# A change to a kernel

A Trainium2 kernel in Tile. Each change is traced through the code before it is run; then its result is given, and at the end why.

## The inputs

From the reference program:

~~~python
kernel_name = 'mk_cond_resid_d1_seqx_r2_696c7f'
~~~

The reference program's inputs, by name, type and shape:

~~~text
x: float32 [4, 1024, 512]
cond_256: float32 [4, 128]
L0_cond_Wq: float32 [512, 512]
L0_cond_Wk: float32 [512, 512]
L0_cond_Wv: float32 [512, 512]
L0_cond_Wo: float32 [512, 512]
L0_cond_g1w: float32 [512, 128]
L0_cond_g1b: float32 [512]
L0_cond_b1w: float32 [512, 128]
L0_cond_b1b: float32 [512]
L0_cond_g2w: float32 [512, 128]
L0_cond_g2b: float32 [512]
L0_cond_b2w: float32 [512, 128]
L0_cond_b2b: float32 [512]
L0_cond_gate_w: float32 [2048, 512]
L0_cond_hid_w: float32 [2048, 512]
L0_cond_out_w: float32 [512, 2048]
~~~

## The kernel

This version passes the check below.

~~~python
import math
from collections import deque
from contextlib import ExitStack
import concourse.bass as bass
import concourse.tile as tile
from concourse import mybir
from concourse.masks import make_identity
from concourse._compat import with_exitstack
F32 = mybir.dt.float32
BF16 = mybir.dt.bfloat16
AF = mybir.ActivationFunctionType
ALU = mybir.AluOpType
AX = mybir.AxisListType
PSUM = bass.MemoryType.PSUM
P = 128
NB = 512
EPS = 1e-6
N_HEADS = 16
@with_exitstack
def tile_cond_transformer_block(
    ctx: ExitStack,
    tc: tile.TileContext,
    x: bass.AP,
    cond_t: bass.AP,
    mod_w: bass.AP,
    mod_b: bass.AP,
    kq_w: bass.AP,
    vo_w: bass.AP,
    gh_w: bass.AP,
    out_w: bass.AP,
    out: bass.AP,
):
    nc = tc.nc
    NBLK, _, C, _ = x.shape
    B = cond_t.shape[1]
    D = C * P
    NF = gh_w.shape[0]
    QB = NBLK // B
    L = QB * NB
    KT = L // P
    QT = NB // P
    DH = D // N_HEADS
    HG = P // DH
    FG = 4
    SCALE = 1.0 / math.sqrt(DH)
    const = ctx.enter_context(tc.tile_pool(name="const", bufs=1))
    sb = ctx.enter_context(tc.tile_pool(name="sb", bufs=1))
    ps_sc = ctx.enter_context(tc.tile_pool(name="ps_sc", bufs=1, space=PSUM))
    ps_av = ctx.enter_context(tc.tile_pool(name="ps_av", bufs=1, space=PSUM))
    ps = ctx.enter_context(tc.tile_pool(name="ps", bufs=3, space=PSUM))
    ident = const.tile([P, P], BF16, tag="ident", name="ident")
    make_identity(nc, ident)
    ones_bf = const.tile([P, P], BF16, tag="ones_bf", name="ones_bf")
    nc.vector.memset(ones_bf, 1.0)
    ones_mean = const.tile([P, P], F32, tag="ones_mean", name="ones_mean")
    nc.vector.memset(ones_mean, 1.0 / D)
    ones_sum = const.tile([P, DH], F32, tag="ones_sum", name="ones_sum")
    nc.vector.memset(ones_sum, 1.0)
    eps = const.tile([P, 1], F32, tag="eps", name="eps")
    nc.vector.memset(eps, EPS)
    split = [const.tile([P, QT, HG, DH], BF16, tag=f"split{i}", name=f"split{i}") for i in range(2)]
    for t in split:
        nc.vector.memset(t, 0.0)
    mod = const.tile([P, 4 * C, B], F32, tag="mod", name="mod")
    wo = const.tile([P, C, D], F32, tag="wo", name="wo")
    condT = const.tile([P, B], F32, tag="condT", name="condT")
    modb = const.tile([P, 4 * C], F32, tag="modb", name="modb")
    modw = sb.tile([P, 4 * D], F32, tag="x2", name="modw", bufs=2)
    nc.scalar.dma_start(out=condT, in_=cond_t)
    nc.scalar.dma_start(out=modb, in_=mod_b)
    nc.scalar.dma_start(out=modw, in_=mod_w)
    columns = [P]
    def mm(dst, w, moving, start: bool, stop: bool):
        n = columns[0]
        for k in range(0, P, n):
            nc.tensor.matmul(dst[k : k + n, :], w[:, k : k + n], moving, start=start, stop=stop)
    y, kq, wkq, v, wv = {}, {}, {}, {}, {}
    oT, x2, res, mT, avs = {}, {}, {}, {}, {}
    av, acc, probs, maxes, h, fw, ow = {}, {}, {}, {}, {}, {}, {}
    def norm(which: int, b: int, dst, tag: str):
        total = None
        for c in range(C):
            sq = sb.tile([P, NB], F32, tag="t", name=f"sq{tag}_{c}", bufs=3)
            nc.scalar.activation(sq, dst[:, c, :], AF.Square)
            if total is None:
                total = sb.tile([P, NB], F32, tag="tot", name=f"tot{tag}", bufs=1)
                first = sq
            elif c == 1:
                nc.gpsimd.tensor_tensor(total, first, sq, ALU.add)
            else:
                nc.gpsimd.tensor_tensor(total, total, sq, ALU.add)
        pm = ps.tile([P, NB], F32, tag="w", name=f"pm{tag}")
        nc.tensor.matmul(pm, ones_mean, total, start=True, stop=True)
        inv = sb.tile([P, NB], F32, tag="v", name=f"inv{tag}", bufs=3)
        nc.scalar.activation(inv, pm, AF.Sqrt, bias=eps)
        nc.vector.reciprocal(inv, inv)
        for c in range(C):
            nc.gpsimd.tensor_tensor(dst[:, c, :], dst[:, c, :], inv, ALU.mult)
            nc.scalar.activation(
                dst[:, c, :],
                dst[:, c, :],
                AF.Identity,
                bias=mod[:, (2 * which + 1) * C + c, b : b + 1],
                scale=mod[:, 2 * which * C + c, b : b + 1],
            )
    def load_y(b: int):
        for half in range(QB):
            t = sb.tile([P, C, NB], F32, tag="y", name=f"y{b}_{half}", bufs=2)
            nc.sync.dma_start(out=t, in_=x[b * QB + half])
            y[b, half] = t
    def load_kq(b: int, hg: int):
        t = sb.tile([P, 2, C, P], F32, tag="wkq", name=f"wkq{b}_{hg}", bufs=2)
        nc.sync.dma_start(out=t, in_=kq_w[hg])
        wkq[b, hg] = t
    def load_v(b: int):
        t = sb.tile([P, C, D], F32, tag="wv", name=f"wv{b}", bufs=1)
        nc.sync.dma_start(out=t, in_=vo_w[0])
        wv[b] = t
    def project_kq(b: int, hg: int, which: int, half: int):
        if (which, half) == (0, 0):
            kq[b, hg] = sb.tile([P, 2, L], F32, tag=f"kq{hg}", name=f"kq{b}_{hg}")
        pp = ps.tile([P, NB], F32, tag="w", name=f"pkq{b}_{hg}_{which}_{half}")
        for c in range(C):
            mm(pp, wkq[b, hg][:, which, c, :], y[b, half][:, c, :], start=(c == 0), stop=(c == C - 1))
        dst = kq[b, hg][:, which, half * NB : (half + 1) * NB]
        nc.scalar.activation(dst, pp, AF.Copy, scale=SCALE if which else 1.0)
    def project_v(b: int, kt: int):
        half, col = divmod(kt * P, NB)
        pp = ps.tile([P, NB], F32, tag="w", name=f"pv{b}_{kt}")
        for c in range(C):
            mm(pp, y[b, half][:, c, col : col + P], wv[b][:, c, :], start=(c == 0), stop=(c == C - 1))
        v[b, kt] = sb.tile([P, D], F32, tag=f"v{kt}", name=f"v{b}_{kt}")
        nc.scalar.copy(v[b, kt], pp)
    def maxima(s: int, i: int):
        n, hg = divmod(s, C)
        b, qb = divmod(n, QB)
        qt, kh = divmod(i, L // NB)
        if i == 0:
            maxes[s] = sb.tile([P, L // NB, QT, HG], F32, tag="maxes", name=f"maxes{s}", bufs=2)
        t = kq[b, hg]
        sc = ps_sc.tile([P, HG, NB], F32, tag="sc", name=f"s{s}_{i}")
        col = qb * NB + qt * P
        for j in range(HG):
            rows = slice(j * DH, (j + 1) * DH)
            nc.tensor.matmul(
                sc[:, j, :], t[rows, 1, col : col + P], t[rows, 0, kh * NB : (kh + 1) * NB], start=True, stop=True
            )
        nc.vector.tensor_reduce(maxes[s][:, kh, qt, :], sc, AX.X, ALU.max)
    def shifts(s: int):
        m = maxes.pop(s)
        top = m[:, 0, :, :]
        for kh in range(1, L // NB):
            nc.vector.tensor_tensor(top, top, m[:, kh, :, :], ALU.max)
        parts = split[s % 2]
        for i in range(3):
            nc.vector.tensor_scalar_mul(parts[:, :, :, i], top, -1.0)
            if i < 2:
                nc.vector.tensor_tensor(top, top, parts[:, :, :, i], ALU.add)
    def shifts_T(s: int):
        parts = split[s % 2]
        pt = ps.tile([P, QT, P], BF16, tag="w", name=f"pt{s}")
        for qt in range(QT):
            nc.tensor.transpose(pt[:, qt, :], parts[:, qt, :, :].rearrange("p h d -> p (h d)"), ident)
        mT[s] = sb.tile([P, NB], BF16, tag="mT", name=f"mT{s}", bufs=2)
        nc.scalar.copy(mT[s], pt.rearrange("p a b -> p (a b)"))
    def exponentials(s: int, kt: int):
        n, hg = divmod(s, C)
        b, qb = divmod(n, QB)
        t = kq[b, hg]
        sc = ps_sc.tile([P, HG, NB], F32, tag="sc", name=f"e{s}_{kt}")
        for j in range(HG):
            rows = slice(j * DH, (j + 1) * DH)
            nc.tensor.matmul(
                sc[:, j, :],
                t[rows, 0, kt * P : (kt + 1) * P],
                t[rows, 1, qb * NB : (qb + 1) * NB],
                start=True,
                stop=False,
            )
        for j in range(HG):
            rows = slice(j * DH, j * DH + 3)
            nc.tensor.matmul(sc[:, j, :], ones_bf[rows, :], mT[s][rows, :], start=False, stop=True)
        p = sb.tile([P, HG, NB], F32, tag="prob", name=f"prob{s}_{kt}", bufs=2)
        nc.scalar.activation(p, sc, AF.Exp)
        probs[s, kt] = p
        if kt == 1:
            acc[s] = sb.tile([P, HG, NB], F32, tag="acc", name=f"acc{s}")
            nc.vector.tensor_tensor(acc[s], probs[s, 0], p, ALU.add)
        elif kt > 1:
            nc.vector.tensor_tensor(acc[s], acc[s], p, ALU.add)
    def weighted(s: int, kt: int):
        n, hg = divmod(s, C)
        b = n // QB
        if kt == 0:
            av[s] = ps_av.tile([P, NB], F32, tag="av", name=f"av{s}")
        p = probs[s, kt]
        for j in range(HG):
            head = hg * HG + j
            nc.tensor.matmul(
                av[s][j * DH : (j + 1) * DH, :],
                v[b, kt][:, head * DH : (head + 1) * DH],
                p[:, j, :],
                start=(kt == 0),
                stop=(kt == KT - 1),
            )
    def normalize(s: int):
        n, hg = divmod(s, C)
        raw = sb.tile([P, NB], F32, tag="v", name=f"avs{s}", bufs=3)
        nc.scalar.copy(raw, av.pop(s))
        total = ps.tile([P, NB], F32, tag="w", name=f"sum{s}")
        a = acc.pop(s)
        for j in range(HG):
            nc.tensor.matmul(total[j * DH : (j + 1) * DH, :], ones_sum, a[:, j, :], start=True, stop=True)
        rec = sb.tile([P, NB], F32, tag="v", name=f"rec{s}", bufs=3)
        nc.vector.reciprocal(rec, total)
        oT[n, hg] = sb.tile([P, NB], F32, tag=f"oT{hg}", name=f"oT{s}")
        nc.gpsimd.tensor_tensor(oT[n, hg], raw, rec, ALU.mult)
    def load_res(n: int):
        res[n] = sb.tile([P, C, NB], F32, tag="res", name=f"res{n}", bufs=2)
        nc.sync.dma_start(out=res[n], in_=x[n])
    def project_out(n: int, d: int):
        if d == 0:
            x2[n] = sb.tile([P, C, NB], F32, tag="x2", name=f"x2_{n}", bufs=2)
        pp = ps.tile([P, NB], F32, tag="w", name=f"po{n}_{d}")
        for c in range(C):
            mm(pp, wo[:, c, d * P : (d + 1) * P], oT[n, c], start=(c == 0), stop=(c == C - 1))
        nc.vector.tensor_tensor(x2[n][:, d, :], pp, res[n][:, d, :], ALU.add)
        nc.gpsimd.tensor_tensor(res[n][:, d, :], res[n][:, d, :], x2[n][:, d, :], ALU.add)
    def load_f(n: int, f: int):
        t = sb.tile([P, 2, C, P], F32, tag="fw", name=f"fw{n}_{f}", bufs=2)
        nc.sync.dma_start(out=t, in_=gh_w[f])
        fw[n, f] = t
        t = sb.tile([P, D], F32, tag="ow", name=f"ow{n}_{f}", bufs=FG + 1)
        nc.sync.dma_start(out=t, in_=out_w[f])
        ow[n, f] = t
    gate = {}
    def hidden(n: int, f: int, a: int):
        if a == 0:
            load_f(n, f)
        pp = ps.tile([P, NB], F32, tag="w", name=f"ph{n}_{f}_{a}")
        for c in range(C):
            mm(pp, fw[n, f][:, a, c, :], x2[n][:, c, :], start=(c == 0), stop=(c == C - 1))
        if a == 0:
            t = sb.tile([P, NB], F32, tag="t", name=f"t{n}_{f}", bufs=3)
            nc.scalar.activation(t, pp, AF.Tanh, scale=0.5)
            h[n, f] = sb.tile([P, NB], F32, tag="h", name=f"h{n}_{f}", bufs=FG + 1)
            nc.vector.scalar_tensor_tensor(h[n, f], t, 1.0, pp, ALU.add, ALU.mult)
        else:
            nc.vector.tensor_tensor(h[n, f], pp, h[n, f], ALU.mult)
    def contract(n: int, g: int, d: int):
        pp = ps.tile([P, NB], F32, tag="w", name=f"pc{n}_{g}_{d}")
        for k in range(FG):
            f = g * FG + k
            mm(pp, ow[n, f][:, d * P : (d + 1) * P], h[n, f], start=(k == 0), stop=(k == FG - 1))
        r = res[n][:, d, :]
        nc.vector.scalar_tensor_tensor(r, pp, 0.5, r, ALU.mult, ALU.add)
        if g == NF // FG - 1:
            nc.sync.dma_start(out=out[n][:, d, :], in_=r)
    NS = NBLK * C
    pinned = {}
    queue = deque()
    def pin(g, fn, *a):
        pinned.setdefault(g, []).append((fn, a))
    for b in range(B):
        g0 = b * QB * C * KT
        if b:
            pin(g0 - 24, load_y, b)
            pin(g0 - 20, lambda b=b: norm(0, b, y[b, 0], f"a{b}_0"))
            pin(g0 - 16, lambda b=b: norm(0, b, y[b, 1], f"a{b}_1"))
        for hg in range(C):
            if (b, hg) > (0, 0):
                pin(max(0, g0 + hg * KT - 10), load_kq, b, hg)
                for k in range(4):
                    pin(g0 + hg * KT - 6 + k, project_kq, b, hg, k // 2, k % 2)
        if b:
            pin(g0 - 4, load_v, b)
        for kt in range(KT):
            pin(g0 + kt + 4, project_v, b, kt)
    for n in range(NBLK):
        g0 = (n + 1) * C * KT
        pin(g0 - 8, load_res, n)
        for d in range(C):
            queue.append((g0 + 9, 1, project_out, (n, d)))
        queue.append((g0 + 10, 0, lambda n: norm(1, n // QB, x2[n], f"f{n}"), (n,)))
        for g in range(NF // FG):
            for k in range(FG):
                for a in range(2):
                    queue.append((g0 + 12, 1, hidden, (n, g * FG + k, a)))
            for d in range(C):
                queue.append((g0 + 12, 1, contract, (n, g, d)))
    def pump(g: int, chains: int):
        while queue and queue[0][0] <= g and (chains > 0 or queue[0][1] == 0):
            _, size, fn, a = queue.popleft()
            fn(*a)
            chains -= size
    with tc.manual_schedule(engines={mybir.EngineType.PE}):
        load_y(0)
        load_kq(0, 0)
        pm = ps.tile([P, 4 * C, B], F32, tag="w", name="pmod")
        for j in range(4 * C):
            nc.tensor.matmul(pm[:, j, :], modw[:, j * P : (j + 1) * P], condT, start=True, stop=True)
        nc.vector.tensor_tensor(mod, pm, modb.unsqueeze(2).to_broadcast([P, 4 * C, B]), ALU.add)
        for half in range(QB):
            norm(0, 0, y[0, half], f"a0_{half}")
        for k in range(4):
            project_kq(0, 0, k // 2, k % 2)
        load_v(0)
        nc.sync.dma_start(out=wo, in_=vo_w[1])
        last = NS * KT + KT
        for g in range(last + 1):
            todo = pinned.pop(g, [])
            n_pin = sum(fn in (project_kq, project_v) for fn, _ in todo)
            if g < NS * KT:
                maxima(*divmod(g, KT))
                if g % KT == KT - 1:
                    shifts(g // KT)
            if g >= KT + 1:
                s, kt = divmod(g - KT - 1, KT)
                weighted(s, kt)
                columns[0] = DH
            for fn, a in todo:
                fn(*a)
            pump(g, 1 - n_pin)
            columns[0] = P
            if g >= KT + 1 and kt == KT - 1:
                normalize(s)
            if KT <= g < NS * KT + KT:
                s, kt = divmod(g - KT, KT)
                if kt == 0:
                    shifts_T(s)
                exponentials(s, kt)
            pump(g, 1)
        pump(1 << 30, 1 << 30)
    assert not queue and not pinned, (len(queue), sorted(pinned))
def kernel(**inputs):
    import numpy as np
    import concourse.bacc as bacc
    from concourse.bass_utils import run_bass_kernel_spmd
    given = {k.removeprefix("L0_cond_"): np.asarray(a) for k, a in inputs.items()}
    x = given["x"]
    B, L, D = x.shape
    C = D // P
    NF = given["gate_w"].shape[0] // P
    NBLK = B * L // NB
    norms = ("g1", "b1", "g2", "b2")
    def inputs_first(w):
        return w.reshape(-1, P, C, P).transpose(0, 3, 2, 1)
    arrays = {
        "x": x.reshape(NBLK, NB, C, P).transpose(0, 3, 2, 1),
        "cond_t": given["cond_256"].T,
        "mod_w": np.concatenate([given[f"{n}w"].T for n in norms], axis=1),
        "mod_b": np.concatenate([given[f"{n}b"].reshape(C, P) for n in norms], axis=0).T,
        "kq_w": np.stack([inputs_first(given["Wk"]), inputs_first(given["Wq"])], axis=2),
        "vo_w": np.stack([given[w].reshape(D, C, P).transpose(2, 1, 0) for w in ("Wv", "Wo")]),
        "gh_w": np.stack([inputs_first(given["gate_w"]), inputs_first(given["hid_w"])], axis=2),
        "out_w": given["out_w"].reshape(D, NF, P).transpose(1, 2, 0),
    }
    arrays = {f"in_{k}": np.ascontiguousarray(a) for k, a in arrays.items()}
    nc = bacc.Bacc("TRN2", target_bir_lowering=False, num_devices=1)
    args = [
        nc.dram_tensor(k, a.shape, mybir.dt.from_np(a.dtype), kind="ExternalInput").ap() for k, a in arrays.items()
    ]
    args.append(nc.dram_tensor("out", arrays["in_x"].shape, F32, kind="ExternalOutput").ap())
    with tile.TileContext(nc) as tc:
        tile_cond_transformer_block(tc, *args)
    got = run_bass_kernel_spmd(nc, [arrays], core_ids=[0]).results[0]["out"]
    return got.transpose(0, 3, 2, 1).reshape(B, L, D)
~~~

## The check

Each version is built for the chip and then run in the instruction-level simulator with its race detector on. The run must end, and the outputs must be finite and agree with the reference within bounds. A version can fail by a data race, a semaphore race, a deadlock, NaN or inf, wrong values, a read of memory that it has not written, or a refusal by the build. The simulator fills memory that was never written with NaN and refuses most reads of bytes that still belong to an earlier tile. Tile gives a tile its slot at its first write; tiles of one tag take their slots in the order in which the code first writes them, while other ready work may be reordered; a deadlock over slots is found when the kernel is built. The race detector takes semaphore waits and drains, with what follows from them, as order. Queue order serves between TensorE's matmuls and transposes, except in the row-tile case below; on another engine it does not order a compute instruction's write after an earlier compute instruction's read, whatever the distance. It also counts as data races, when nothing orders them, two engines on one PSUM bank and 32-partition quadrant, reads included; two matmuls from different row tiles of one tiling mode into one bank and quadrant; and two Pool instructions in which different Q7 cores both read or both write the same 16 partitions, the cores being counted from each operand's start partition. A wait on an engine's compute instruction covers its earlier compute instructions. Most reads of SBUF or PSUM bytes last written under another tensor's name are refused, padding included.

## Change 1, to the kernel above

~~~diff
--- before.py
+++ after.py
@@ -38,62 +38,79 @@
     QB = NBLK // B
     L = QB * NB
     KT = L // P
-    QT = NB // P
     DH = D // N_HEADS
     HG = P // DH
     FG = 4
+    HQ = 256
+    QT = HQ // P
+    UN = KT // 2
+    RAW = 7
+    PACE = 1.7
     SCALE = 1.0 / math.sqrt(DH)
     const = ctx.enter_context(tc.tile_pool(name="const", bufs=1))
     sb = ctx.enter_context(tc.tile_pool(name="sb", bufs=1))
     ps_sc = ctx.enter_context(tc.tile_pool(name="ps_sc", bufs=1, space=PSUM))
     ps_av = ctx.enter_context(tc.tile_pool(name="ps_av", bufs=1, space=PSUM))
     ps = ctx.enter_context(tc.tile_pool(name="ps", bufs=3, space=PSUM))
-    ident = const.tile([P, P], BF16, tag="ident", name="ident")
+    ident = const.tile([P, P], F32, tag="ident", name="ident")
     make_identity(nc, ident)
-    ones_bf = const.tile([P, P], BF16, tag="ones_bf", name="ones_bf")
-    nc.vector.memset(ones_bf, 1.0)
+    ident_bf = const.tile([P, P], BF16, tag="ident_bf", name="ident_bf")
+    make_identity(nc, ident_bf)
     ones_mean = const.tile([P, P], F32, tag="ones_mean", name="ones_mean")
     nc.vector.memset(ones_mean, 1.0 / D)
     ones_sum = const.tile([P, DH], F32, tag="ones_sum", name="ones_sum")
     nc.vector.memset(ones_sum, 1.0)
     eps = const.tile([P, 1], F32, tag="eps", name="eps")
     nc.vector.memset(eps, EPS)
-    split = [const.tile([P, QT, HG, DH], BF16, tag=f"split{i}", name=f"split{i}") for i in range(2)]
+    NP = 3 * HG
+    split = [const.tile([P, QT, P], BF16, tag=f"split{i}", name=f"split{i}") for i in range(2)]
     for t in split:
         nc.vector.memset(t, 0.0)
+    pick = const.tile([NP, HG], F32, tag="pick", name="pick")
+    nc.vector.tensor_reduce(pick, ident[:NP, :NP].rearrange("p (h i) -> p h i", i=3), AX.X, ALU.add)
+    select = const.tile([NP, HG, P], BF16, tag="select", name="select")
+    nc.vector.tensor_copy(select, pick.unsqueeze(2).to_broadcast([NP, HG, P]))
     mod = const.tile([P, 4 * C, B], F32, tag="mod", name="mod")
     wo = const.tile([P, C, D], F32, tag="wo", name="wo")
     condT = const.tile([P, B], F32, tag="condT", name="condT")
     modb = const.tile([P, 4 * C], F32, tag="modb", name="modb")
-    modw = sb.tile([P, 4 * D], F32, tag="x2", name="modw", bufs=2)
+    modw = sb.tile([P, 4 * D], F32, tag="b", name="modw", bufs=2)
     nc.scalar.dma_start(out=condT, in_=cond_t)
     nc.scalar.dma_start(out=modb, in_=mod_b)
     nc.scalar.dma_start(out=modw, in_=mod_w)
+    kq_s = {(b, hg): tc.dram_tile([P, 2, L], F32, name=f"kqs{b}_{hg}") for b in range(B) for hg in range(C)}
+    v_s = [tc.dram_tile([P, C, KT, P], F32, name=f"vs{b}") for b in range(B)]
     columns = [P]
     def mm(dst, w, moving, start: bool, stop: bool):
         n = columns[0]
         for k in range(0, P, n):
             nc.tensor.matmul(dst[k : k + n, :], w[:, k : k + n], moving, start=start, stop=stop)
-    y, kq, wkq, v, wv = {}, {}, {}, {}, {}
-    oT, x2, res, mT, avs = {}, {}, {}, {}, {}
-    av, acc, probs, maxes, h, fw, ow = {}, {}, {}, {}, {}, {}, {}
-    def norm(which: int, b: int, dst, tag: str):
+    y, wkq, wv, kq, v = {}, {}, {}, {}, {}
+    raw, rmax, shift, mT, av, acc, avs, oT = {}, {}, {}, {}, {}, {}, {}, {}
+    x2, res, h, fw, ow = {}, {}, {}, {}, {}
+    state = {}
+    def norm_squares(dst, tag: str):
         total = None
         for c in range(C):
             sq = sb.tile([P, NB], F32, tag="t", name=f"sq{tag}_{c}", bufs=3)
             nc.scalar.activation(sq, dst[:, c, :], AF.Square)
-            if total is None:
+            if c == 0:
                 total = sb.tile([P, NB], F32, tag="tot", name=f"tot{tag}", bufs=1)
                 first = sq
             elif c == 1:
                 nc.gpsimd.tensor_tensor(total, first, sq, ALU.add)
             else:
                 nc.gpsimd.tensor_tensor(total, total, sq, ALU.add)
+        state[tag] = total
+    def norm_root(tag: str):
         pm = ps.tile([P, NB], F32, tag="w", name=f"pm{tag}")
-        nc.tensor.matmul(pm, ones_mean, total, start=True, stop=True)
-        inv = sb.tile([P, NB], F32, tag="v", name=f"inv{tag}", bufs=3)
+        mm(pm, ones_mean, state.pop(tag), True, True)
+        inv = sb.tile([P, NB], F32, tag="inv", name=f"inv{tag}", bufs=1)
         nc.scalar.activation(inv, pm, AF.Sqrt, bias=eps)
         nc.vector.reciprocal(inv, inv)
+        state[tag] = inv
+    def norm_apply(which: int, b: int, dst, tag: str):
+        inv = state.pop(tag)
         for c in range(C):
             nc.gpsimd.tensor_tensor(dst[:, c, :], dst[:, c, :], inv, ALU.mult)
             nc.scalar.activation(
@@ -103,235 +120,353 @@
                 bias=mod[:, (2 * which + 1) * C + c, b : b + 1],
                 scale=mod[:, 2 * which * C + c, b : b + 1],
             )
-    def load_y(b: int):
-        for half in range(QB):
-            t = sb.tile([P, C, NB], F32, tag="y", name=f"y{b}_{half}", bufs=2)
-            nc.sync.dma_start(out=t, in_=x[b * QB + half])
-            y[b, half] = t
-    def load_kq(b: int, hg: int):
-        t = sb.tile([P, 2, C, P], F32, tag="wkq", name=f"wkq{b}_{hg}", bufs=2)
+    def load_y(b: int, half: int):
+        t = sb.tile([P, C, NB], F32, tag="a", name=f"y{b}_{half}", bufs=3)
+        nc.sync.dma_start(out=t, in_=x[b * QB + half])
+        y[b, half] = t
+    def load_wkq(hg: int):
+        t = sb.tile([P, 2, C, P], F32, tag="fw", name=f"wkq{hg}", bufs=3)
         nc.sync.dma_start(out=t, in_=kq_w[hg])
-        wkq[b, hg] = t
-    def load_v(b: int):
-        t = sb.tile([P, C, D], F32, tag="wv", name=f"wv{b}", bufs=1)
-        nc.sync.dma_start(out=t, in_=vo_w[0])
-        wv[b] = t
+        wkq[hg] = t
     def project_kq(b: int, hg: int, which: int, half: int):
-        if (which, half) == (0, 0):
-            kq[b, hg] = sb.tile([P, 2, L], F32, tag=f"kq{hg}", name=f"kq{b}_{hg}")
         pp = ps.tile([P, NB], F32, tag="w", name=f"pkq{b}_{hg}_{which}_{half}")
         for c in range(C):
-            mm(pp, wkq[b, hg][:, which, c, :], y[b, half][:, c, :], start=(c == 0), stop=(c == C - 1))
-        dst = kq[b, hg][:, which, half * NB : (half + 1) * NB]
-        nc.scalar.activation(dst, pp, AF.Copy, scale=SCALE if which else 1.0)
+            mm(pp, wkq[hg][:, which, c, :], y[b, half][:, c, :], c == 0, c == C - 1)
+        def evict():
+            t = sb.tile([P, NB], F32, tag="t", name=f"st{b}_{hg}_{which}_{half}", bufs=3)
+            nc.scalar.activation(t, pp, AF.Copy, scale=SCALE if which else 1.0)
+            nc.sync.dma_start(out=kq_s[b, hg][:, which, half * NB : (half + 1) * NB], in_=t)
+        return evict
     def project_v(b: int, kt: int):
         half, col = divmod(kt * P, NB)
         pp = ps.tile([P, NB], F32, tag="w", name=f"pv{b}_{kt}")
         for c in range(C):
-            mm(pp, y[b, half][:, c, col : col + P], wv[b][:, c, :], start=(c == 0), stop=(c == C - 1))
-        v[b, kt] = sb.tile([P, D], F32, tag=f"v{kt}", name=f"v{b}_{kt}")
-        nc.scalar.copy(v[b, kt], pp)
-    def maxima(s: int, i: int):
-        n, hg = divmod(s, C)
+            mm(pp, y[b, half][:, c, col : col + P], wv[0][:, c, :], c == 0, c == C - 1)
+        def evict():
+            t = sb.tile([P, NB], F32, tag="t", name=f"sv{b}_{kt}", bufs=3)
+            nc.scalar.copy(t, pp)
+            nc.sync.dma_start(out=v_s[b][:, :, kt, :], in_=t.rearrange("p (a c) -> p a c", a=C))
+        return evict
+    def load_kq(m: int):
+        n, hg = divmod(m, C)
         b, qb = divmod(n, QB)
-        qt, kh = divmod(i, L // NB)
-        if i == 0:
-            maxes[s] = sb.tile([P, L // NB, QT, HG], F32, tag="maxes", name=f"maxes{s}", bufs=2)
-        t = kq[b, hg]
-        sc = ps_sc.tile([P, HG, NB], F32, tag="sc", name=f"s{s}_{i}")
-        col = qb * NB + qt * P
-        for j in range(HG):
-            rows = slice(j * DH, (j + 1) * DH)
-            nc.tensor.matmul(
-                sc[:, j, :], t[rows, 1, col : col + P], t[rows, 0, kh * NB : (kh + 1) * NB], start=True, stop=True
-            )
-        nc.vector.tensor_reduce(maxes[s][:, kh, qt, :], sc, AX.X, ALU.max)
-    def shifts(s: int):
-        m = maxes.pop(s)
-        top = m[:, 0, :, :]
-        for kh in range(1, L // NB):
-            nc.vector.tensor_tensor(top, top, m[:, kh, :, :], ALU.max)
-        parts = split[s % 2]
+        t = sb.tile([P, L + NB], F32, tag="kq", name=f"kq{m}", bufs=2)
+        nc.sync.dma_start(out=t[:, :L], in_=kq_s[b, hg][:, 0, :])
+        nc.sync.dma_start(out=t[:, L:], in_=kq_s[b, hg][:, 1, qb * NB : (qb + 1) * NB])
+        kq[m] = t
+    def load_v(m: int):
+        n, hg = divmod(m, C)
+        t = sb.tile([P, KT, P], F32, tag="v", name=f"v{m}", bufs=2)
+        nc.sync.dma_start(out=t, in_=v_s[n // QB][:, hg, :, :])
+        v[m] = t
+    def scores(r: int):
+        j, u = divmod(r, UN)
+        m, qh = divmod(j, NB // HQ)
+        t = kq[m]
+        sc = ps_sc.tile([P, HG, 2, HQ], F32, tag="sc", name=f"sc{r}")
+        q0 = L + qh * HQ
+        for k in range(2):
+            kt = 2 * u + k
+            for i in range(HG):
+                rows = slice(i * DH, (i + 1) * DH)
+                nc.tensor.matmul(
+                    sc[:, i, k, :], t[rows, kt * P : (kt + 1) * P], t[rows, q0 : q0 + HQ], start=True, stop=True
+                )
+        raw[r] = sb.tile([P, HG, 2, HQ], F32, tag="raw", name=f"raw{r}", bufs=RAW)
+        state["sc", r] = sc
+    def keep(r: int):
+        nc.scalar.copy(raw[r], state.pop(("sc", r)))
+    def running_max(r: int):
+        j, u = divmod(r, UN)
+        if u == 0:
+            return
+        if u == 1:
+            rmax[j] = sb.tile([P, HG, 2, HQ], F32, tag="rmax", name=f"rmax{j}")
+            nc.vector.tensor_tensor(rmax[j], raw[r - 1], raw[r], ALU.max)
+        else:
+            nc.vector.tensor_tensor(rmax[j], rmax[j], raw[r], ALU.max)
+    def fold_max(j: int):
+        t = rmax[j]
+        nc.vector.tensor_tensor(t[:, :, 0, :], t[:, :, 0, :], t[:, :, 1, :], ALU.max)
+    def max_T(j: int):
+        pt = ps_sc.tile([P, HQ // P, HG, P], F32, tag="sc", name=f"mt{j}")
+        for qt in range(HQ // P):
+            for i in range(HG):
+                nc.tensor.transpose(pt[:, qt, i, :], rmax[j][:, i, 0, qt * P : (qt + 1) * P], ident)
+        state["mt", j] = pt
+    def parts(j: int):
+        top = sb.tile([P, HQ // P, HG], F32, tag="top", name=f"top{j}")
+        nc.vector.tensor_reduce(top, state.pop(("mt", j)), AX.X, ALU.max)
+        to = split[j % 2][:, :, :NP].rearrange("p a (h i) -> p a h i", i=3)
         for i in range(3):
-            nc.vector.tensor_scalar_mul(parts[:, :, :, i], top, -1.0)
+            nc.vector.tensor_scalar_mul(to[:, :, :, i], top, -1.0)
             if i < 2:
-                nc.vector.tensor_tensor(top, top, parts[:, :, :, i], ALU.add)
-    def shifts_T(s: int):
-        parts = split[s % 2]
-        pt = ps.tile([P, QT, P], BF16, tag="w", name=f"pt{s}")
-        for qt in range(QT):
-            nc.tensor.transpose(pt[:, qt, :], parts[:, qt, :, :].rearrange("p h d -> p (h d)"), ident)
-        mT[s] = sb.tile([P, NB], BF16, tag="mT", name=f"mT{s}", bufs=2)
-        nc.scalar.copy(mT[s], pt.rearrange("p a b -> p (a b)"))
-    def exponentials(s: int, kt: int):
-        n, hg = divmod(s, C)
-        b, qb = divmod(n, QB)
-        t = kq[b, hg]
-        sc = ps_sc.tile([P, HG, NB], F32, tag="sc", name=f"e{s}_{kt}")
-        for j in range(HG):
-            rows = slice(j * DH, (j + 1) * DH)
-            nc.tensor.matmul(
-                sc[:, j, :],
-                t[rows, 0, kt * P : (kt + 1) * P],
-                t[rows, 1, qb * NB : (qb + 1) * NB],
-                start=True,
-                stop=False,
-            )
-        for j in range(HG):
-            rows = slice(j * DH, j * DH + 3)
-            nc.tensor.matmul(sc[:, j, :], ones_bf[rows, :], mT[s][rows, :], start=False, stop=True)
-        p = sb.tile([P, HG, NB], F32, tag="prob", name=f"prob{s}_{kt}", bufs=2)
-        nc.scalar.activation(p, sc, AF.Exp)
-        probs[s, kt] = p
-        if kt == 1:
-            acc[s] = sb.tile([P, HG, NB], F32, tag="acc", name=f"acc{s}")
-            nc.vector.tensor_tensor(acc[s], probs[s, 0], p, ALU.add)
-        elif kt > 1:
-            nc.vector.tensor_tensor(acc[s], acc[s], p, ALU.add)
-    def weighted(s: int, kt: int):
-        n, hg = divmod(s, C)
-        b = n // QB
-        if kt == 0:
-            av[s] = ps_av.tile([P, NB], F32, tag="av", name=f"av{s}")
-        p = probs[s, kt]
-        for j in range(HG):
-            head = hg * HG + j
-            nc.tensor.matmul(
-                av[s][j * DH : (j + 1) * DH, :],
-                v[b, kt][:, head * DH : (head + 1) * DH],
-                p[:, j, :],
-                start=(kt == 0),
-                stop=(kt == KT - 1),
-            )
-    def normalize(s: int):
-        n, hg = divmod(s, C)
-        raw = sb.tile([P, NB], F32, tag="v", name=f"avs{s}", bufs=3)
-        nc.scalar.copy(raw, av.pop(s))
-        total = ps.tile([P, NB], F32, tag="w", name=f"sum{s}")
-        a = acc.pop(s)
-        for j in range(HG):
-            nc.tensor.matmul(total[j * DH : (j + 1) * DH, :], ones_sum, a[:, j, :], start=True, stop=True)
-        rec = sb.tile([P, NB], F32, tag="v", name=f"rec{s}", bufs=3)
-        nc.vector.reciprocal(rec, total)
-        oT[n, hg] = sb.tile([P, NB], F32, tag=f"oT{hg}", name=f"oT{s}")
-        nc.gpsimd.tensor_tensor(oT[n, hg], raw, rec, ALU.mult)
+                nc.vector.tensor_tensor(top, top, to[:, :, :, i], ALU.add)
+    def parts_T(j: int):
+        pt = ps.tile([P, HQ // P, P], BF16, tag="w", name=f"pt{j}")
+        for qt in range(HQ // P):
+            nc.tensor.transpose(pt[:, qt, :], split[j % 2][:, qt, :], ident_bf)
+        mT[j] = sb.tile([NP, HQ], BF16, tag="mT", name=f"mT{j}", bufs=2)
+        nc.scalar.copy(mT[j], pt[:NP, :, :].rearrange("p a b -> p (a b)"))
+    def spread(j: int):
+        shift[j] = sb.tile([P, HG, HQ], F32, tag="shift", name=f"shift{j}")
+        t = mT.pop(j)
+        for k in range(0, HG, 2):
+            pp = ps.tile([P, 2, HQ], F32, tag="w", name=f"sp{j}_{k}")
+            for i in range(2):
+                nc.tensor.matmul(pp[:, i, :], select[:, k + i, :], t, start=True, stop=True)
+            nc.scalar.copy(shift[j][:, k : k + 2, :], pp)
+    def shifted(r: int):
+        t = raw[r]
+        nc.vector.tensor_tensor(
+            t, t, shift[r // UN].unsqueeze(2).to_broadcast([P, HG, 2, HQ]), ALU.add
+        )
+    def exponential(r: int):
+        nc.scalar.activation(raw[r], raw[r], AF.Exp)
+    def weighted(r: int):
+        j, u = divmod(r, UN)
+        m = j // (NB // HQ)
+        if u == 0:
+            av[j] = ps_av.tile([P, HQ], F32, tag="av", name=f"av{j}")
+        for k in range(2):
+            kt = 2 * u + k
+            for i in range(HG):
+                nc.tensor.matmul(
+                    av[j][i * DH : (i + 1) * DH, :],
+                    v[m][:, kt, i * DH : (i + 1) * DH],
+                    raw[r][:, i, k, :],
+                    start=(kt == 0),
+                    stop=(kt == KT - 1),
+                )
+    def accumulate(r: int):
+        j, u = divmod(r, UN)
+        if u == 0:
+            return
+        if u == 1:
+            acc[j] = sb.tile([P, HG, 2, HQ], F32, tag="acc", name=f"acc{j}")
+            nc.vector.tensor_tensor(acc[j], raw[r - 1], raw[r], ALU.add)
+        else:
+            nc.vector.tensor_tensor(acc[j], acc[j], raw[r], ALU.add)
+    def fold_sum(j: int):
+        t = acc[j]
+        nc.vector.tensor_tensor(t[:, :, 0, :], t[:, :, 0, :], t[:, :, 1, :], ALU.add)
+    def take_av(j: int):
+        avs[j] = sb.tile([P, HQ], F32, tag="avs", name=f"avs{j}", bufs=2)
+        nc.scalar.copy(avs[j], av.pop(j))
+    def sums(j: int):
+        total = ps.tile([P, HQ], F32, tag="w", name=f"sum{j}")
+        a = acc.pop(j)
+        for i in range(HG):
+            nc.tensor.matmul(total[i * DH : (i + 1) * DH, :], ones_sum, a[:, i, 0, :], start=True, stop=True)
+        state["sum", j] = total
+    def normalize(j: int):
+        m, qh = divmod(j, NB // HQ)
+        n, hg = divmod(m, C)
+        rec = sb.tile([P, HQ], F32, tag="rec", name=f"rec{j}", bufs=2)
+        nc.vector.reciprocal(rec, state.pop(("sum", j)))
+        if qh == 0:
+            oT[n, hg] = sb.tile([P, NB], F32, tag=f"oT{hg}", name=f"oT{m}")
+        nc.gpsimd.tensor_tensor(oT[n, hg][:, qh * HQ : (qh + 1) * HQ], avs.pop(j), rec, ALU.mult)
     def load_res(n: int):
-        res[n] = sb.tile([P, C, NB], F32, tag="res", name=f"res{n}", bufs=2)
+        res[n] = sb.tile([P, C, NB], F32, tag="b", name=f"res{n}", bufs=2)
         nc.sync.dma_start(out=res[n], in_=x[n])
     def project_out(n: int, d: int):
         if d == 0:
-            x2[n] = sb.tile([P, C, NB], F32, tag="x2", name=f"x2_{n}", bufs=2)
+            x2[n] = sb.tile([P, C, NB], F32, tag="a", name=f"x2_{n}", bufs=3)
         pp = ps.tile([P, NB], F32, tag="w", name=f"po{n}_{d}")
         for c in range(C):
-            mm(pp, wo[:, c, d * P : (d + 1) * P], oT[n, c], start=(c == 0), stop=(c == C - 1))
-        nc.vector.tensor_tensor(x2[n][:, d, :], pp, res[n][:, d, :], ALU.add)
-        nc.gpsimd.tensor_tensor(res[n][:, d, :], res[n][:, d, :], x2[n][:, d, :], ALU.add)
+            mm(pp, wo[:, c, d * P : (d + 1) * P], oT[n, c], c == 0, c == C - 1)
+        def evict():
+            nc.vector.tensor_tensor(x2[n][:, d, :], pp, res[n][:, d, :], ALU.add)
+            nc.gpsimd.tensor_tensor(res[n][:, d, :], res[n][:, d, :], x2[n][:, d, :], ALU.add)
+        return evict
     def load_f(n: int, f: int):
-        t = sb.tile([P, 2, C, P], F32, tag="fw", name=f"fw{n}_{f}", bufs=2)
+        t = sb.tile([P, 2, C, P], F32, tag="fw", name=f"fw{n}_{f}", bufs=3)
         nc.sync.dma_start(out=t, in_=gh_w[f])
         fw[n, f] = t
         t = sb.tile([P, D], F32, tag="ow", name=f"ow{n}_{f}", bufs=FG + 1)
         nc.sync.dma_start(out=t, in_=out_w[f])
         ow[n, f] = t
-    gate = {}
     def hidden(n: int, f: int, a: int):
         if a == 0:
             load_f(n, f)
         pp = ps.tile([P, NB], F32, tag="w", name=f"ph{n}_{f}_{a}")
         for c in range(C):
-            mm(pp, fw[n, f][:, a, c, :], x2[n][:, c, :], start=(c == 0), stop=(c == C - 1))
-        if a == 0:
-            t = sb.tile([P, NB], F32, tag="t", name=f"t{n}_{f}", bufs=3)
-            nc.scalar.activation(t, pp, AF.Tanh, scale=0.5)
-            h[n, f] = sb.tile([P, NB], F32, tag="h", name=f"h{n}_{f}", bufs=FG + 1)
-            nc.vector.scalar_tensor_tensor(h[n, f], t, 1.0, pp, ALU.add, ALU.mult)
-        else:
-            nc.vector.tensor_tensor(h[n, f], pp, h[n, f], ALU.mult)
+            mm(pp, fw[n, f][:, a, c, :], x2[n][:, c, :], c == 0, c == C - 1)
+        def evict():
+            if a == 0:
+                t = sb.tile([P, NB], F32, tag="t", name=f"t{n}_{f}", bufs=3)
+                nc.scalar.activation(t, pp, AF.Tanh, scale=0.5)
+                h[n, f] = sb.tile([P, NB], F32, tag="h", name=f"h{n}_{f}", bufs=FG + 1)
+                nc.vector.scalar_tensor_tensor(h[n, f], t, 1.0, pp, ALU.add, ALU.mult)
+            else:
+                nc.vector.tensor_tensor(h[n, f], pp, h[n, f], ALU.mult)
+        return evict
     def contract(n: int, g: int, d: int):
         pp = ps.tile([P, NB], F32, tag="w", name=f"pc{n}_{g}_{d}")
         for k in range(FG):
             f = g * FG + k
-            mm(pp, ow[n, f][:, d * P : (d + 1) * P], h[n, f], start=(k == 0), stop=(k == FG - 1))
-        r = res[n][:, d, :]
-        nc.vector.scalar_tensor_tensor(r, pp, 0.5, r, ALU.mult, ALU.add)
-        if g == NF // FG - 1:
-            nc.sync.dma_start(out=out[n][:, d, :], in_=r)
-    NS = NBLK * C
+            mm(pp, ow[n, f][:, d * P : (d + 1) * P], h[n, f], k == 0, k == FG - 1)
+        def evict():
+            r = res[n][:, d, :]
+            nc.vector.scalar_tensor_tensor(r, pp, 0.5, r, ALU.mult, ALU.add)
+            if g == NF // FG - 1:
+                nc.sync.dma_start(out=out[n][:, d, :], in_=r)
+        return evict
+    NR = NBLK * C * (NB // HQ) * UN
+    BS = C * (NB // HQ) * UN
+    MS = BS // C
     pinned = {}
+    first = deque()
     queue = deque()
     def pin(g, fn, *a):
         pinned.setdefault(g, []).append((fn, a))
-    for b in range(B):
-        g0 = b * QB * C * KT
-        if b:
-            pin(g0 - 24, load_y, b)
-            pin(g0 - 20, lambda b=b: norm(0, b, y[b, 0], f"a{b}_0"))
-            pin(g0 - 16, lambda b=b: norm(0, b, y[b, 1], f"a{b}_1"))
+    def chains_of(b: int, half: int):
+        todo = []
         for hg in range(C):
-            if (b, hg) > (0, 0):
-                pin(max(0, g0 + hg * KT - 10), load_kq, b, hg)
-                for k in range(4):
-                    pin(g0 + hg * KT - 6 + k, project_kq, b, hg, k // 2, k % 2)
-        if b:
-            pin(g0 - 4, load_v, b)
-        for kt in range(KT):
-            pin(g0 + kt + 4, project_v, b, kt)
+            todo.append((load_wkq, project_kq, (b, hg, 0, half)))
+            todo.append((None, project_kq, (b, hg, 1, half)))
+        for kt in range(half * KT // 2, (half + 1) * KT // 2):
+            todo.append((None, project_v, (b, kt)))
+        return todo
+    def enqueue(g: int, load, fn, a):
+        queue.append((g, load, fn, a))
+    for kt in range(KT):
+        enqueue(0, None, project_v, (0, kt))
+    for hg in range(1, C):
+        enqueue(0, load_wkq, project_kq, (0, hg, 0, 0))
+        enqueue(0, None, project_kq, (0, hg, 0, 1))
+        enqueue(0, None, project_kq, (0, hg, 1, 0))
+    for hg in range(C):
+        enqueue(0, load_wkq, project_kq, (0, hg, 1, 1))
+    for b in range(1, B):
+        for half in range(QB):
+            s = (len(queue) + 1) // 2
+            if s > BS + 7:
+                s += 2
+            pin(s - 7, load_y, b, half)
+            pin(s - 5, lambda b=b, half=half: norm_squares(y[b, half], f"a{b}_{half}"))
+            pin(s - 4, norm_root, f"a{b}_{half}")
+            pin(s - 3, lambda b=b, half=half: norm_apply(0, b, y[b, half], f"a{b}_{half}"))
+            for load, fn, a in chains_of(b, half):
+                enqueue(s, load, fn, a)
     for n in range(NBLK):
-        g0 = (n + 1) * C * KT
-        pin(g0 - 8, load_res, n)
+        g0 = (n + 1) * BS
+        pin(g0 - 2, load_res, n)
         for d in range(C):
-            queue.append((g0 + 9, 1, project_out, (n, d)))
-        queue.append((g0 + 10, 0, lambda n: norm(1, n // QB, x2[n], f"f{n}"), (n,)))
+            first.append((g0 + 7, None, project_out, (n, d)))
+        pin(g0 + 9, lambda n=n: norm_squares(x2[n], f"f{n}"))
+        pin(g0 + 10, norm_root, f"f{n}")
+        pin(g0 + 10, lambda n=n: norm_apply(1, n // QB, x2[n], f"f{n}"))
         for g in range(NF // FG):
             for k in range(FG):
                 for a in range(2):
-                    queue.append((g0 + 12, 1, hidden, (n, g * FG + k, a)))
+                    enqueue(g0 + 12, None, hidden, (n, g * FG + k, a))
             for d in range(C):
-                queue.append((g0 + 12, 1, contract, (n, g, d)))
-    def pump(g: int, chains: int):
-        while queue and queue[0][0] <= g and (chains > 0 or queue[0][1] == 0):
-            _, size, fn, a = queue.popleft()
-            fn(*a)
-            chains -= size
-    with tc.manual_schedule(engines={mybir.EngineType.PE}):
-        load_y(0)
-        load_kq(0, 0)
+                enqueue(g0 + 12, None, contract, (n, g, d))
+    for m in range(1, NBLK * C):
+        pin(m * MS - 2, load_kq, m)
+    for m in range(NBLK * C):
+        pin(m * MS + 4, load_v, m)
+    def chain(g: int):
+        q = first if first and first[0][0] <= g else queue
+        if not q or q[0][0] > g:
+            return None
+        _, load, fn, a = q.popleft()
+        if load is not None:
+            load(a[1])
+        return fn(*a)
+    with tc.manual_schedule(
+        engines={mybir.EngineType.PE, mybir.EngineType.DVE, mybir.EngineType.Activation}
+    ):
+        load_y(0, 0)
+        load_y(0, 1)
+        load_wkq(0)
         pm = ps.tile([P, 4 * C, B], F32, tag="w", name="pmod")
-        for j in range(4 * C):
-            nc.tensor.matmul(pm[:, j, :], modw[:, j * P : (j + 1) * P], condT, start=True, stop=True)
+        for i in range(4 * C):
+            nc.tensor.matmul(pm[:, i, :], modw[:, i * P : (i + 1) * P], condT, start=True, stop=True)
         nc.vector.tensor_tensor(mod, pm, modb.unsqueeze(2).to_broadcast([P, 4 * C, B]), ALU.add)
         for half in range(QB):
-            norm(0, 0, y[0, half], f"a0_{half}")
-        for k in range(4):
-            project_kq(0, 0, k // 2, k % 2)
-        load_v(0)
+            norm_squares(y[0, half], f"a0_{half}")
+            norm_root(f"a0_{half}")
+            norm_apply(0, 0, y[0, half], f"a0_{half}")
+        for which, half in ((0, 0), (0, 1), (1, 0)):
+            project_kq(0, 0, which, half)()
+        load_kq(0)
+        wv[0] = sb.tile([P, C, D], F32, tag="b", name="wv", bufs=2)
+        nc.sync.dma_start(out=wv[0], in_=vo_w[0])
         nc.sync.dma_start(out=wo, in_=vo_w[1])
-        last = NS * KT + KT
-        for g in range(last + 1):
-            todo = pinned.pop(g, [])
-            n_pin = sum(fn in (project_kq, project_v) for fn, _ in todo)
-            if g < NS * KT:
-                maxima(*divmod(g, KT))
-                if g % KT == KT - 1:
-                    shifts(g // KT)
-            if g >= KT + 1:
-                s, kt = divmod(g - KT - 1, KT)
-                weighted(s, kt)
-                columns[0] = DH
-            for fn, a in todo:
+        late = None
+        credit = 0.0
+        g = 0
+        while g < NR + 11 or pinned:
+            kind = g % UN
+            r_x, r_v = g - UN - 1, g - UN - 2
+            x_on, v_on = 0 <= r_x < NR, 0 <= r_v < NR
+            j_m = g // UN - 1
+            m_on = 0 <= j_m < NR // UN
+            j_s = g // UN - 2
+            s_on = 0 <= j_s < NR // UN
+            columns[0] = DH
+            if g < NR:
+                scores(g)
+            if x_on and kind != 1:
+                shifted(r_x)
+            if late is not None:
+                late()
+                late = None
+            for fn, a in pinned.pop(g, []):
                 fn(*a)
-            pump(g, 1 - n_pin)
-            columns[0] = P
-            if g >= KT + 1 and kt == KT - 1:
-                normalize(s)
-            if KT <= g < NS * KT + KT:
-                s, kt = divmod(g - KT, KT)
-                if kt == 0:
-                    shifts_T(s)
-                exponentials(s, kt)
-            pump(g, 1)
-        pump(1 << 30, 1 << 30)
-    assert not queue and not pinned, (len(queue), sorted(pinned))
+            if kind == 1 and m_on:
+                spread(j_m)
+            if g < NR:
+                keep(g)
+            if kind == 1:
+                if v_on:
+                    accumulate(r_v)
+                if x_on:
+                    shifted(r_x)
+            if x_on:
+                exponential(r_x)
+            if v_on:
+                weighted(r_v)
+            if kind == 1 and s_on:
+                take_av(j_s)
+            if kind == 2 and s_on:
+                sums(j_s)
+            credit = min(credit + (2.0 if g < BS + 18 else PACE), 2.9)
+            evict = None
+            if credit >= 1:
+                evict = chain(g)
+                credit -= evict is not None
+            if kind != 1 and v_on:
+                accumulate(r_v)
+            if g < NR:
+                running_max(g)
+            if kind == 2 and s_on:
+                normalize(j_s)
+            if evict is not None:
+                evict()
+            if kind == UN - 1 and g < NR:
+                fold_max(g // UN)
+            if kind == 1 and s_on:
+                fold_sum(j_s)
+            if kind == 0 and m_on:
+                columns[0] = P
+                max_T(j_m)
+                parts(j_m)
+            if credit >= 1:
+                late = chain(g)
+                credit -= late is not None
+            if kind == 0 and m_on:
+                parts_T(j_m)
+            g += 1
+        columns[0] = P
+        if late is not None:
+            late()
+        while first or queue:
+            chain(1 << 30)()
+    assert not pinned, sorted(pinned)
 def kernel(**inputs):
     import numpy as np
     import concourse.bacc as bacc
~~~

### Trace

1. The diff in order:
 - Constants: `HQ = 256`, `QT = 2`, `UN = KT // 2`, `RAW = 7`, `PACE = 1.7`; `ident` becomes F32, with new `ident_bf`, `pick`, `select` and a flat `split`.
 - `modw` moves to tag "b"; DRAM tiles `kq_s` and `v_s` are new.
 - `norm` splits into squares, root and apply.
 - The loads use tags "a", "fw", "kq", "v"; projections return `evict` closures and stage through DRAM.
 - Scores are kept in SBUF `raw`; maxima use `rmax`, `max_T`, `parts`, `parts_T`, `spread`; exponentials run in place.
 - `weighted`, `accumulate`, `sums` and `normalize` work on 256 queries.
 - `x2` moves to tag "a" and `res` to "b".
 - The scheduler gets queues `first` and `queue`, pins, `credit` and `late`; DVE and Activation become manual too.

2. Sizes. `project_v` puts D columns in `[P, NB]`, so D = 512, C = 4, DH = 32, HG = 4. The old `y[b, 0]`, `y[b, 1]` give QB = 2, L = 1024, KT = 8, UN = 4, MS = 8, BS = 32. The inputs give B = 4 (`x`) and NF = 2048 // 128 = 16 (`gate_w`). `2.0 if g < BS + 18` and `s > BS + 7` suit B = 4, and a pace of 1.7 over 32 steps (54) suits NF = 16 (48 chains plus 4).

3. Space. PSUM: "sc" is 8192 bytes = 4 banks, "av" 1, "w" 3, total 8. SBUF "sb": a 24576, b 16384, t 6144, tot and inv 4096, fw 12288, kq 12288, v 8192, raw 57344, rmax 8192, top 32, mT 1024, shift 4096, acc 8192, avs and rec 4096, oT 8192, ow and h 20480: 195616. Constants are about 12000. The sum, near 207600, is under about 208 KiB.

4. Do row tiles share a bank in `scores`? `sc[:, i, k, :]` starts at byte 2048·i + 1024·k, so head i owns bank i. Both k writes come from one row tile, and nothing accumulates. `keep` reads the whole tile before the slot moves on. Clean.

5. Shift path. `pick[p, h]` sums `ident` over three columns, giving 1 where p // 3 == h. `select` is [12, 4, 128], and `spread` contracts 12 rows of `mT`. `parts(j)` runs at g = 4j+4, `spread(j)` at 4j+5, and the first `shifted(4j)` follows it at kind 1. `shift` is last read at 4j+8 and rewritten at 4j+9. The order holds.

6. Slot question: RAW = 7. `keep(g)` wants the slot of `raw[g-7]`. At kind 3, `accumulate(g-6)` still reads that tile and is written later in the code. It sits on DVE and needs `exponential(g-6)` and, for the slot of `acc`, `sums`, both from step g-1, so DVE runs ahead while Activation waits. There is no cycle.

7. DRAM staging. Two chains per step run early. The 8 `project_v` chains end with the late one of step 3, evicted in step 4 before pinned `load_v(0)`. `load_kq(1)` at g = 6 follows 12 chains and needs indices 8, 9, 10. Both are written first.

8. The PSUM accumulation in `weighted` uses quadrants i and start only at kt 0. `take_av` at 4j+9 follows the last matmul and the next `av` begins at 4j+10. `sums` at 4j+10 precedes the next `acc` at 4j+11. `normalize` of the block's last half is at g0+6, and `project_out` begins at g0+7.

9. Question: are all four `project_out` evictions ahead of `norm_squares(x2[n])`, pinned at g0+9? The pin ignores how many chains have run. Chains need `credit >= 1` each, so steps g0+7 and g0+8 must each issue two. For n = 0 (steps 39 and 40) credit is 2.9 in each, falling to 0.9: four chains, the last evicted by `late()` at 41 before the pin. Good.

10. For n = 1 the steps are 71, 72 and the pin is at 73. With B = 4, chains stay at two per step through 49 (projections end at 48, hidden starts at 49). With B = 2, hidden starts at 44, also two per step. Either way credit after 49 is 2.9 − 2 = 0.8999999999999999. From 50 the addition is 1.7.
 - 50: about 2.6, two chains, 0.6 left.
 - 51: about 2.3, two, 0.3 left.
 - 52: near 2.0.

11. Near 2.0 decides, so doubles matter. Sum at 50: 2.59999999999999987 is a tie and rounds to 2.59999999999999964. At 51, 2.29999999999999960 rounds to 2.29999999999999982. At 52, 0.29999999999999982 + 1.7 = 1.9999999999999998, below 2. One chain runs and 0.9999999999999998 fails the second test. Ten steps issue 17 chains and return to the same phase, lower. In units of 2^-52, the shortfall is 1 at 52, 5 at 62 and 9 at 72: each ten additions lose 2 from the double 1.7 and 2 from rounding.

12. Is credit reset by an empty queue before 71? By the end of step 70, B = 4 has issued 2+17+17+2 = 38 of 48 chains; B = 2 has issued 12+17+17+2 = 48, the last one in step 70. So credit after 70 is just under 0.6. Step 71: about 2.3, d = 0 and d = 1. Step 72: 1.999999999999998, only d = 2, evicted in that step, and `late` stays None.

13. Step 73: `for fn, a in pinned.pop(g, [])` runs `norm_squares(x2[1], "f1")` before `chain(g)`. It reads `dst[:, c, :]` for c = 3. The first writer of that slice, `nc.vector.tensor_tensor(x2[n][:, d, :], pp, ...)` with d = 3, comes later in the code. Tile orders a read after writes already traced, so nothing supplies that slice. The "a" slot there holds bytes of an earlier `y` tile, under another name.

14. Remaining places. For "b", `res` of block n+2 takes the slot of `res` n; 50 chains per block cover 48. The "w" ring never holds more than three tiles in code order. Whether `dram_tile` is accepted in this form rests on unseen code.

15. Weighing: the read at step 73 is fixed by the Python arithmetic on every schedule, given NF = 16. The simulator should refuse the read of `x2_1[:, 3, :]`, bytes last written under a `y` name, ahead of any numeric comparison. The forecast is that failure.

Verdict before the run: it reads memory that it has not written, or goes out of bounds (chance of passing: 14 in 100).

### Result

The version read memory that it had not written, or went out of bounds.

~~~text
RuntimeError: Attempt to read data for sbuf tensor x2_1_5398 (id: 482) accessed memory that's potentially conflicting with
  - y3_0_2273 (line 124, id: 221)
~~~

## Trying a fix

Step 13 found this fault: `x2_1` (id 482) is read by `norm_squares` at step 73 before `project_out(1, 3)` writes its last slice, whose bytes still belong to `y3_0` (id 221). The credit must guarantee four `first` chains in two steps, whatever its rounding.

~~~diff
--- before.py
+++ after.py
@@ -435,5 +435,6 @@
             if kind == 2 and s_on:
                 sums(j_s)
-            credit = min(credit + (2.0 if g < BS + 18 else PACE), 2.9)
+            due = bool(first) and first[0][0] <= g
+            credit = min(credit + (2.0 if due or g < BS + 18 else PACE), 2.9)
             evict = None
             if credit >= 1:
~~~

Credit never falls below 0, so adding 2.0 while `first` is due leaves at least 2 and issues two chains at g0+7 and two at g0+8. The last is evicted by `late()` at g0+9, ahead of the pin, in every block. No tile or space changes; later chains only move slightly earlier behind their own step limits. The main risk is a race or wrong value that the first stop hid. Chance of passing: 84 in 100.

The patched version passed the check.

The pass confirms the cause: with 2.0 added while `first` is due, all four `project_out` evictions precede the pin. The patched version was not run on a chip. The patch cures the fault and gives up only the 1.7 pace in those steps. "The credit must guarantee" names one way: queueing the norm behind `project_out`, as before the change, would also supply the order.

## Why change 1 failed

The deciding rule is the check's: most reads of SBUF or PSUM bytes last written under another tensor's name are refused, and this one was. Before the change, `norm` stood in the same FIFO behind `project_out`, so no credit could let it pass them.

A chip would be harmed (not run): no earlier write exists for Tile to order the read behind, so old `y` values would enter block 1's normalization.

The trace in hindsight. The cause was right. Steps 10 to 13 decided it, and their arithmetic holds when recounted.

B = 4 and NF = 16 can be read from the printed inputs. The tile `y3_0` requires at least four batches, which settles the B = 2 branch. The failure also limits NF from below. With B = 4, an NF of 12 would give block 0 only 36 chains, all issued by step 69, and credit would be back at 2.9 in step 71, so all four `project_out` evictions would precede the pin. The first run also settled that the space and `dram_tile` doubts did not stop the build, and the pass of the patched version shows no second fault behind the first.

To carry over. When a consumer is pinned to a step and its producers are issued by a fractional credit, show for every block that the last producer's eviction precedes the pin in code. A lower bound on the chains issued is enough, as in the patch. Where the count turns on a value next to a threshold, as the 2.0 here, carry the credit in real doubles.
